# A change to a kernel

A Trainium2 kernel in raw Bass. Each change is traced through the code before it is run; then its result is given, and at the end why.

## The inputs

From the reference program:

~~~python
kernel_name = 'mk_early_fusion_d1_tok_img2048_r4_7557e0'
~~~

The reference program's inputs, by name, type and shape:

~~~text
x: float32 [64, 64, 64, 2]
txt: float32 [64, 77, 512]
L0_tok_A: float32 [64, 64, 64, 2]
L0_tok_B: float32 [64, 64, 2]
L0_tok_log_dt: float32 [64, 1]
L0_attn_w_qkv: float32 [768, 512]
L0_attn_b_qkv: float32 [768]
L0_attn_w_out: float32 [512, 512]
L0_attn_b_out: float32 [512]
L0_ffn_weight: float32 [512, 512]
L0_ffn_bias: float32 [512]
~~~

## The kernel

This version passes the check below. Parts that the changes do not touch are left out, as marked.

~~~python
# ... lines 1 to 3 stand in the diff
from concourse import mybir
F32 = mybir.dt.float32
F16 = mybir.dt.float16
I32 = mybir.dt.int32
ALU = mybir.AluOpType
ACT = mybir.ActivationFunctionType
AX = mybir.AxisListType
P = 128
B, TK, TT, D = 64, 64, 77, 512
S = TK + TT
NS, L = 64, 512
G, R, HD = 8, 4, 16
KB = D // P
EPS = 1e-5
LN_SCALE = 1024.0
PAIRS = B // 2
TILE = 94
NT = 2 * S // TILE
# ... lines 22 to 27 stand in the diff
def sliding(nc, ctx):
    def sb(name, shape, dt):
        return ctx.enter_context(nc.sbuf_tensor(name, shape, dt))
    def pb(name, shape, dt=F32):
        return ctx.enter_context(nc.psum_tensor(name, shape, dt))
    def sem(name):
        return ctx.enter_context(nc.semaphore(name))
    return sb, pb, sem
def constants_and_weights(nc, T, wq_t, bqk_t, bv_row, wo_t, b_out, wf_t, b_ffn):
    with ExitStack() as ctx:
        sb, pb, sem = sliding(nc, ctx)
# ... lines 39 to 43 left out
        bv = sb("bv_raw", [P, P], F32)
# ... lines 45 to 53 left out
        with nc.Block() as block:
            @block.sync
            def _(sp):
                sp.dma_start(wq[:], wq_t.rearrange("(m p) c -> p m c", p=P)).then_inc(loaded, 16)
                sp.dma_start(wo[:], wo_t).then_inc(loaded, 16)
                sp.dma_start(wf[:], wf_t.rearrange("(m p) o -> p m o", p=P)).then_inc(loaded, 16)
                sp.dma_start(bqk[:], bqk_t).then_inc(loaded, 16)
                sp.dma_start(bv[:], bv_row.partition_broadcast(P)).then_inc(loaded, 16)
                sp.dma_start(T.bo[:], b_out.partition_broadcast(P)).then_inc(loaded, 16)
                sp.dma_start(T.bf[:], b_ffn.partition_broadcast(P)).then_inc(loaded, 16)
                sp.wait_ge(loaded, 16 * 7)
            @block.gpsimd
            def _(pool):
                n = [0]
                def step(ins):
                    n[0] += 1
                    ins.then_inc(consts, 1)
                    pool.wait_ge(consts, n[0])
                def keep_within(ap, pattern, width):
                    step(pool.affine_select(out=ap, in_=ap, compare_op=ALU.is_ge, fill=0.0, base=0,
                                            pattern=[[-a, c] for a, c in pattern], channel_multiplier=1))
                    step(pool.affine_select(out=ap, in_=ap, compare_op=ALU.is_ge, fill=0.0, base=width - 1,
# ... lines 76 to 81 stand in the diff
                step(pool.tensor_copy(T.ident16[:], T.ident[:]))
                step(pool.memset(T.group_mask[:], 1.0))
                keep_within(T.group_mask[:], [[HD, G]], HD)
                step(pool.memset(T.rem_select[:], 0.0))
                for piece in range(2):
                    v = T.rem_select[:].rearrange("p (g t) -> p g t", g=G)
                    step(pool.affine_select(out=v, in_=v, compare_op=ALU.not_equal, fill=NEG, base=-G * piece,
                                            pattern=[[-1, G], [0, REM]], channel_multiplier=1))
                for parity in range(2):
                    step(pool.memset(T.ones_half[:, parity], 0.0))
                    step(pool.memset(T.ones_half[:, parity, HD * parity:HD * parity + HD], 1.0))
                step(pool.memset(T.minus_half[:], -0.5))
                step(pool.memset(T.ones128[:], 1.0))
                step(pool.memset(T.sign[0:64], 1.0))
                step(pool.memset(T.sign[64:128], -1.0))
                step(pool.memset(T.unit_block[:], 0.0))
                step(pool.tensor_copy(T.unit_block[0:64, :], T.ident[0:64, 0:64]))
                for par in range(2):
                    step(pool.memset(T.v_pad[par][:], 0.0))
                    step(pool.memset(T.qs[par][64:MROWS], 0.0))
                    step(pool.memset(T.ks_max[par][64:MROWS], 0.0))
                    step(pool.memset(T.ks_exp[par][64:MROWS], 0.0))
                    step(pool.memset(T.ks_exp[par][64:66], NEG))
                pool.wait_ge(reduced, 4)
                pool.partition_all_reduce(tot[:, 0:2], red[:, 0:2], P, bass.bass_isa.ReduceOp.max).then_inc(total, 1)
                pool.partition_all_reduce(tot[:, 2:3], red[:, 2:3], P, bass.bass_isa.ReduceOp.add).then_inc(total, 1)
                pool.partition_all_reduce(tot[:, 3:4], red[:, 3:4], P, bass.bass_isa.ReduceOp.max).then_inc(total, 1)
            @block.vector
            def _(dve):
                n = [0]
                def step(ins):
                    n[0] += 1
                    ins.then_inc(chain, 1)
                    dve.wait_ge(chain, n[0])
# ... lines 116 to 118 left out
                dve.tensor_reduce(red[:, 2:3], wf[:], AX.XY, ALU.add, apply_absolute_value=True).then_inc(reduced, 1)
                step(dve.tensor_reduce(sc[:, 0:1], bqk[:], AX.X, ALU.max, apply_absolute_value=True))
                step(dve.tensor_reduce(sc[:, 1:2], bv[:], AX.X, ALU.max, apply_absolute_value=True))
# ... lines 122 to 124 left out
                step(dve.scalar_tensor_tensor(sc[:, 2:3], tot[:, 0:1], float(D), tot[:, 3:4], ALU.mult, ALU.add))
# ... lines 126 to 158 left out
            def _(act):
                act.wait_ge(chain, 9)
                act.activation(T.wq[:, 0].rearrange("p f m c -> p (f m c)"), wq[:].rearrange("p f c -> p (f c)"), ACT.Copy,
                               scale=T.c_wq[:, 0:1]).then_inc(hi_ready, 1)
                act.activation(T.wo[:, 0], wo[:], ACT.Copy, scale=T.c_wo[:, 0:1]).then_inc(hi_ready, 1)
def state_space_kernel(nc, T, hk, c_t, a_t, b_t, log_dt):
    NC_ = 2
    ITERS = NS // (HC * NC_)
    with ExitStack() as ctx:
        sb, pb, sem = sliding(nc, ctx)
# ... lines 169 to 173 left out
        rr = [sb(f"residual{c}", [P, HC, P], F32) for c in range(NC_)]
# ... lines 175 to 182 left out
        half = sb("half_step", [P, NS + HC * NC_], F32)
# ... lines 184 to 211 left out
        with nc.Block() as block:
            @block.sync
            def _(sp):
                sp.dma_start(half[:, 0:NS], log_dt.partition_broadcast(P)).then_inc(loaded0, 16)
                sp.dma_start(bcol[:], b_t).then_inc(loaded0, 16)
# ... lines 217 to 223 left out
                def load_c(it, c):
                    sp.dma_start(craw[c][:], c_t[:, bass.ds(it * (HC * NC_) + HC * c, HC), :]).then_inc(c_loaded[c], 16)
# ... lines 226 to 232 left out
                with sp.Fori(0, ITERS - 1) as it:
# ... lines 234 to 236 left out
                    for c in range(NC_):
                        sp.wait_ge(by_act[c], value(ACT_EV, it, "c_t"))
# ... lines 239 to 250 left out
            def _(pool):
                with pool.Fori(0, ITERS) as it:
                    for c in range(NC_):
                        pool.wait_ge(a_loaded[c], it * 48 + 48)
                        pool.wait_ge(small_ready[c], it + 1)
                        pool.tensor_tensor(raw[c][:], raw[c][:], small[c][:, 0:2, :].unsqueeze(3).broadcast_to([P, 2, HC, NS]),
                                           ALU.mult).then_inc(by_pool[c], 1)
                        pool.wait_ge(by_pool[c], value(POOL_EV, it, "half_a"))
                        pool.tensor_tensor(mh[c][:].rearrange("p h (t j) -> p t h j", t=2), raw[c][:],
                                           T.ident[:].rearrange("p (t j) -> p t j", t=2).unsqueeze(2).broadcast_to([P, 2, HC, NS]),
                                           ALU.add).then_inc(by_pool[c], 1)
                        pool.wait_ge(by_pool[c], value(POOL_EV, it, "m_back"))
            @block.tensor
            def _(pe):
# ... lines 265 to 345 left out
            def _(dve):
# ... lines 347 to 349 left out
                dve.tensor_scalar(half[:, 0:NS], half[:, 0:NS], 0.5, None, ALU.mult).then_inc(const_dve, 1)
                dve.wait_ge(const_dve, 1)
                dve.tensor_tensor(hb[:, 0:NS], half[:, 0:NS], bcol[:], ALU.mult).then_inc(const_dve, 1)
# ... lines 353 to 360 left out
                with dve.Fori(0, ITERS) as it:
# ... lines 362 to 367 left out
                    def bank(c):
                        return pq[c][:, 0:2, :].rearrange("p a (b j) -> p (a b) j", j=P)
                    for c in range(NC_):
# ... lines 371 to 373 left out
                        dve.reciprocal(al[c][:, 1, :], al[c][:, 0, :]).then_inc(by_dve[c], 1)
                        wd(c, "alpha")
                        dve.tensor_scalar(al[c][:, 2, :], al[c][:, 1, :], -1.0, None, ALU.mult).then_inc(by_dve[c], 1)
# ... lines 377 to 381 left out
                        dve.tensor_tensor(yy[c][:], rr[c][:], heads(T.ident[:]), ALU.add).then_inc(by_dve[c], 1)
                    for k in range(1, DOUBLINGS):
                        for c in range(NC_):
                            wp(c, f"r{k}")
                            wd(c, "y_first" if k == 1 else f"r{k - 1}")
                            dve.tensor_tensor(yy[c][:], yy[c][:], bank(c), ALU.add).then_inc(by_dve[c], 1)
                            if k == DOUBLINGS - 1:
                                wd(c, f"r{k}")
                                dve.tensor_tensor(yy[c][:], yy[c][:], al[c][:, 1, :].unsqueeze(2).broadcast_to([P, HC, P]),
                                                  ALU.mult).then_inc(by_dve[c], 1)
                    for c in range(NC_):
                        wp(c, "inverse")
                        dve.scalar_tensor_tensor(nx[c][:, :, 0:P], bank(c), 2.0, heads(T.ident[:]), ALU.mult, ALU.subtract).then_inc(by_dve[c], 1)
                        wa(c, "d_t2")
                        dve.tensor_tensor(dt_[c][:], dt_[c][:], heads(T.ident[:]), ALU.subtract).then_inc(by_dve[c], 1)
                    for c in range(NC_):
                        wp(c, "x_first")
                        dve.tensor_tensor(nx[c][:, :, P:P + 1], small[c][:, 2, :].unsqueeze(2), pq[c][:, :, 0:1], ALU.add).then_inc(by_dve[c], 1)
# ... lines 400 to 415 left out
            def _(act):
                act.wait_ge(loaded0, 32)
                act.activation(half[:, 0:NS], half[:, 0:NS], ACT.Exp).then_inc(const_act, 1)
# ... lines 419 to 424 left out
                def iteration(it, first):
# ... lines 426 to 435 left out
                    for k in range(DOUBLINGS - 1):
                        for c in range(NC_):
# ... lines 438 to 440 left out
                            act.copy(rr[c][:], pa[c][:]).then_inc(by_act[c], 1)
# ... lines 442 to 444 left out
                    for c in range(NC_):
                        act.wait_ge(c_loaded[c], it * 16 + 16)
                        act.activation(ct[c][:], craw[c][:], ACT.Copy, scale=T.sign[:, 0:1]).then_inc(by_act[c], 1)
# ... lines 448 to 458 left out
class Pair:
    def __init__(self, turn, off):
        self.turn, self.off, self.par = turn, off, off % 2
    def at(self, a, c=0):
        return a * self.off + c if self.turn is None else self.turn * (2 * a) + (a * self.off + c)
    def half(self, a, c=0):
        return a * (self.off // 2) + c if self.turn is None else self.turn * a + (a * (self.off // 2) + c)
# ... lines 466 to 468 left out
        return self.turn is not None or 0 <= self.off < PAIRS
    def first(self):
        return self.turn is None and self.off == 0
# ... lines 472 to 477 stand in the diff
    def parse(text):
        return [(w.split(".")[0], int(w.split(".")[1]) if "." in w else 0) for w in text.split()]
    even = parse("PV1a T1.0 RELOAD LOAD T1.1 PV1b T1.2 PV1 QK.0 REC1 QK.1 INV1 QKP.0 LN2Y.0 OUT1 QK.2 QKP.1 LN2P.0 QK.3 QKP.2 LN2Y.1 QK.4 QKP.3 LN2P.1 "
                 "PV0a QKP.4 QKMOVE LN2Y.2 T2.0 PV0b LN2P.2 T2.1 MP PV0 BF.0 REC0 T2.2 INV0 "
                 "BF.1 MT MMOVE OUT0 BF.2 F.0 STORE.0 F.1 STORE.1 F.2 STORE.2")
    odd = parse("PV1a LN1S.0 PV1b V.0 LN1S.1 PV1 BO.0 REC1 V.1 INV1 LN1S.2 Oa.0 LN1 OUT1 O.0 BO.1 LN1Y.0 Oa.1 O.1 LN1P.0 LN2S.0 LN1Y.1 PV0a BO.2 PV0b "
                "LN1P.1 MP LN2S.1 PV0 Oa.2 LN1Y.2 REC0 INV0 MT MMOVE O.2 LN1P.2 LN2S.2 OUT0 LN2")
    out = []
    for rest in (even, odd):
        total = sum(WEIGHT.get(kind, 0) for kind, _ in rest)
        placed, now = [], 0
        for i, step in enumerate(rest):
            now += WEIGHT.get(step[0], 0)
            placed.append((now / total, 1, i, step))
# ... lines 492 to 497 stand in the diff
STEPS = schedule()
PSUM_USERS = ("T1", "T2", "QK", "F", "V", "O", "MT")
PER_PAIR = {"T1": NT, "T2": NT, "QK": R + 1, "F": NT, "V": 2, "O": NT, "MT": 2}
SHIFT = {"T1": 1, "QK": 1, "V": 1, "O": -1, "T2": -2, "F": -2}
USES = [(kind, k if kind != "MT" else (b + 1) % 2, SHIFT[kind] if kind != "MT" else (b + 1) // 2)
        for b in range(2) for kind, k in STEPS[b] if kind in PSUM_USERS]
def bank_of(kind, k):
    return next(i for i, u in enumerate(USES) if u[0] == kind and u[1] == k) % 2
def bank_before(slot, kind, k):
    at = next(i for i, u in enumerate(USES) if u[0] == kind and u[1] == k)
    for back in range(4):
        uses = [(i, u) for i, u in enumerate(USES) if i % 2 == at % 2 and (back > 0 or i < at)]
# ... lines 510 to 514 left out
def blocks(nc, T, h_text, hk, out):
    scratch = nc.dram_tensor("stack_scratch", (2, P, 2, 2 * R * S + 2 * S), F16).ap()
    QC = 2 * R * S
    with ExitStack() as ctx:
        sb, pb, sem = sliding(nc, ctx)
        hx = sb("h_rows", [TILE, NT, D], F32)
        hr = sb("h_again", [TILE, NT, D], F32)
        h2 = sb("h_after_attention", [TILE, NT, D], F32)
        yn2 = [sb(f"normed2_{i}", [TILE, D], F32) for i in range(2)]
        xp = {w: sb(f"normed_pieces{w}", [TILE, NT, 2, D], F16) for w in (1, 2)}
        xt = {w: sb(f"normed_t{w}", [P, 2, KB, 2 * S], F16) for w in (1, 2)}
        st = {w: sb(f"ln_stats{w}", [TILE, NT, 6], F32) for w in (1, 2)}
        mv = {w: sb(f"ln_mean_var{w}", [TILE, NT, 2], F32) for w in (1, 2)}
        ve = {w: sb(f"ln_var_eps{w}", [TILE, NT], F32) for w in (1, 2)}
        rs = {w: sb(f"ln_rstd{w}", [TILE, NT], F32) for w in (1, 2)}
        yq = [sb(f"qk_f32_{i}", [P, 2 * S], F32) for i in range(2)]
# ... lines 531 to 541 stand in the diff
        gen = [pb(f"p_gen{i}", [P, 512]) for i in range(2)]
        psc = [pb(f"p_scores{i}", [P, 512]) for i in range(2)]
        pst = [pb(f"p_scores_t{i}", [P, 512]) for i in range(2)]
        pso = pb("p_attn_out", [P, 512])
        psd = pb("p_row_sums", [P, 512])
# ... lines 547 to 552 left out
        ln_rs = {w: sem(f"ln{w}_rstd_ready") for w in (1, 2)}
        yn_ready = {w: sem(f"ln{w}_normed") for w in (1, 2)}
        hi_ready = {w: sem(f"ln{w}_hi_ready") for w in (1, 2)}
        lo_ready = {w: sem(f"ln{w}_lo_ready") for w in (1, 2)}
# ... lines 557 to 563 stand in the diff
        spilled = [sem(f"stack_written{i}") for i in range(2)]
        stacked_exp = [sem(f"stack_exp_loaded{i}") for i in range(2)]
        stacked = [sem(f"stack_loaded{i}") for i in range(2)]
        k_rem_ready = sem("k_rem_ready")
        s_done = sem("scores_computed")
        s_max = sem("scores_maxed")
        mp_step = sem("max_piece_step")
# ... lines 571 to 576 stand in the diff
        o_hi = sem("attn_hi_ready")
        o_lo = sem("attn_lo_ready")
        def normed(w, k, p):
            return hx[:, k, :] if w == 1 else yn2[(k + p.par) % 2][:]
        def gen16(kind, k):
            return gen[bank_of(kind, k)][:].bitcast(F16)
# ... lines 583 to 590 left out
        def steps(slot):
            for b in range(2):
                for kind, k in STEPS[b]:
# ... lines 594 to 597 left out
                    elif kind.startswith("PV1") or kind in ("REC1", "INV1", "OUT1"):
                        p, bb = slot.plus(b - 1), (b + 1) % 2
                    elif kind in ("T1", "QK", "QKP", "QKMOVE", "V"):
                        p = slot.plus(1)
                    elif kind in ("LN1S", "LN1", "LN1Y", "LOAD") or kind == "LN1P":
# ... lines 603 to 610 left out
            def at(src, b, t0, n):
                return src[bass.ds(p.at(2, b), 1), t0:t0 + n, :]
# ... lines 613 to 620 left out
        with nc.Block() as block:
            @block.sync
            def _(sp):
                def emit(slot):
                    for kind, k, p, b in steps(slot):
                        if kind == "LOAD":
                            if not p.first():
                                sp.wait_ge(lo_ready[1], p.at(NT))
                            for dst, src in h_parts(hx, p):
                                sp.dma_start(dst, src).then_inc(h_loaded, 16)
                        elif kind == "RELOAD":
                            if not p.first():
                                sp.wait_ge(taken["O"], p.at(NT))
                            for dst, src in h_parts(hr, p):
                                sp.dma_start(dst, src).then_inc(h_reloaded, 16)
                        elif kind == "QKMOVE":
# ... lines 637 to 639 left out
                            sp.wait_ge(spilled[p.par], p.half(16, 16))
                            src = scratch[p.par].rearrange("(g d) l c -> l d g c", g=G)
                            for j in range(4):
                                rows = slice(HD * j, HD * j + HD)
                                sp.dma_start(T.qs[p.par][rows, :, :], src[j % 2, :, :, 0:QC]).then_inc(stacked[p.par], 16)
                                sp.dma_start(T.ks_max[p.par][rows, :, :], src[j // 2, :, :, QC:]).then_inc(stacked[p.par], 16)
                            for j in range(4):
                                sp.dma_start(T.ks_exp[p.par][HD * j:HD * j + HD, :, :], src[j // 2, :, :, QC:]).then_inc(stacked_exp[p.par], 16)
                        elif kind == "MMOVE":
                            sp.wait_ge(taken["MT"], p.at(2, b + 1))
# ... lines 650 to 652 left out
                        elif kind == "STORE":
                            sp.wait_ge(taken["F"], p.at(NT, k + 1))
                            dst = out.rearrange("(q b) t d -> q (b t) d", b=2)[bass.ds(p.at(1), 1)]
                            sp.dma_start(dst[:, TILE * k:TILE * k + TILE, :].rearrange("q t d -> t q d"), h2[:, k:k + 1, :]).then_inc(out_stored[k], 16)
# ... lines 657 to 660 left out
            def _(pe):
                def free_bank(slot_pair, kind, k):
                    shift = SHIFT[kind] if kind != "MT" else 1 - k
                    before = bank_before(slot_pair.plus(-shift), kind, k)
                    if before:
                        pe.wait_ge(taken[before[0]], before[2].at(PER_PAIR[before[0]], before[1] + 1))
                def emit(slot):
                    for kind, k, p, b in steps(slot):
# ... lines 669 to 677 left out
                        elif kind == "QK":
                            pe.wait_ge(taken["T1"], p.at(NT, NT))
# ... lines 680 to 687 left out
                        elif kind == "V":
                            pe.wait_ge(taken["T1"], p.at(NT, NT))
                            pe.wait_ge(x_rem_ready, p.at(2, k + 1))
                            free_bank(p, kind, k)
                            bank = gen[bank_of(kind, k)]
                            for part in range(2):
                                n = 0
                                for f in range(KB):
                                    for lx, lw in ((0, 0), (1, 0), (0, 1)):
                                        if part == 0:
                                            dst, lhs = bank[:, 0:P], xt[1][:, lx, f, S * k:S * k + P]
                                        else:
                                            dst = bank[0:G * REM, P:2 * P]
# ... lines 701 to 704 left out
                        elif kind in ("Oa", "O"):
                            if kind == "Oa":
                                pe.wait_ge(o_hi, p.at(4, 4))
                                pe.wait_ge(o_lo, p.at(4, 4))
# ... lines 709 to 715 left out
                        elif kind == "F":
                            pe.wait_ge(taken["T2"], p.at(NT, k + 1))
# ... lines 718 to 725 left out
                        elif kind == "S":
                            if k == 0 and b == 0:
                                pe.wait_ge(stacked[p.par], p.half(16 * 8, 16 * 8))
# ... lines 729 to 732 left out
                            for j, tile in enumerate(tiles):
                                if what == "main":
                                    r, g = tile
                                    lhs = T.qs[p.par][0:MROWS, g, R * S * b + S * r:R * S * b + S * r + P]
                                    dst = psc[k % 2][:, S * j:S * j + S]
# ... lines 738 to 752 left out
                        elif kind == "E":
                            h, g = E_UNITS[k]
                            if k == 0:
                                pe.wait_ge(taken["MT"], p.at(2, b + 1))
                                pe.wait_ge(k_rem_ready, p.at(2, b + 1))
                            if k == 1 and b == 0:
                                pe.wait_ge(stacked_exp[p.par], p.half(16 * 4, 16 * 4))
                            if k == 1:
                                pe.wait_ge(m_stacked, p.at(64, 32 * b + 32))
                            if not (p.first() and b == 0 and k < 2):
                                pe.wait_ge(e_exp, p.at(2 * NEU, NEU * b + k - 1))
                            c0 = R * S * b + 2 * S * h
                            if g < G:
                                ins = pe.matmul(pst[k % 2][:, 0:2 * S], T.ks_exp[p.par][0:MROWS, g, S * b:S * b + P],
                                                T.qs[p.par][0:MROWS, g, c0:c0 + 2 * S], start=True, stop=True)
                            else:
                                dst = pst[k % 2][0:G * REM, 0:2 * S]
                                for n, (lk, lq) in enumerate(((0, 0), (0, 1), (1, 0), (1, 1))):
                                    pe.matmul(dst, kr[p.par][b][:, lk].rearrange("p g t -> p (g t)"), qn[p.par][:, lq, c0:c0 + 2 * S],
                                              start=(n == 0), stop=False)
                                ins = pe.matmul(dst, T.rem_select[:], mt[:].rearrange("p r t -> p (r t)")[:, 2 * S * h:2 * S * h + 2 * S],
                                                start=False, stop=True)
                            ins.then_inc(e_done, 1)
# ... lines 776 to 802 stand in the diff
                def emit(slot):
                    for kind, k, p, b in steps(slot):
                        if kind == "QK":
                            act.wait_ge(done["QK"], p.at(R + 1, k + 1))
                            if not (p.first() and k < 2):
                                act.wait_ge(q_hi, p.at(R + 1, k - 1))
                                act.wait_ge(q_lo, p.at(R + 1, k - 1))
                            act.activation(yq[k % 2 if p.par == 0 else (k + 1) % 2][:], gen[bank_of(kind, k)][:, 0:2 * S], ACT.Identity,
                                           bias=T.bq[:, k:k + 1], scale=T.f_qkv[:, 0:1]).then_inc(taken["QK"], 1)
                        elif kind == "QKMOVE":
                            act.wait_ge(taken["T1"], p.at(NT, NT))
                            if not p.first():
                                act.wait_ge(done["V"], p.at(2))
                            for bb in range(2):
                                src = xt[1][:, :, :, S * bb + P:S * bb + S].rearrange("p l f t -> p (l f) t").unsqueeze(2)
                                act.copy(xr[bb][:].rearrange("p x (g t) -> p x g t", g=G),
                                         src.broadcast_to([P, 2 * KB, G, REM])).then_inc(x_rem_ready, 1)
                        elif kind == "E":
                            h, g = E_UNITS[k]
                            act.wait_ge(e_done, p.at(2 * NEU, NEU * b + k + 1))
# ... lines 823 to 830 stand in the diff
                            if not p.first():
                                act.wait_ge(done[f"T{w}"], p.at(NT, k - NT + 1))
                            act.copy(xp[w][:, k, 0, :], normed(w, k, p)).then_inc(hi_ready[w], 1)
                        elif kind in ("OUT0", "OUT1"):
                            k = int(kind[3])
                            act.wait_ge(oy_ready, p.at(4, 2 * b + k + 1))
                            if not (p.turn is None and p.off < 2) and b == 0 and k == 0:
                                act.wait_ge(done["O"], p.at(NT, -NT))
                            act.copy(ot[p.par][:, 0, 2 * k:2 * k + 2, S * b:S * b + S],
                                     oy[k][:].rearrange("p (r t) -> p r t", r=2)).then_inc(o_hi, 1)
                slots(act, emit)
            @block.gpsimd
            def _(pool):
                def emit(slot):
                    for kind, k, p, b in steps(slot):
                        if kind in ("LN1", "LN2"):
                            w = int(kind[2])
                            pool.wait_ge(ln_ve[w], p.at(1, 1))
                            pool.tensor_tensor(rs[w][:], ve[w][:], T.minus_half[0:TILE, 0:NT], ALU.pow).then_inc(ln_rs[w], 1)
                        elif kind in ("LN1P", "LN2P"):
                            w = int(kind[2])
                            pool.wait_ge(hi_ready[w], p.at(NT, k + 1))
                            pool.tensor_tensor(xp[w][:, k, 1, :], normed(w, k, p), xp[w][:, k, 0, :],
                                               ALU.subtract).then_inc(lo_ready[w], 1)
                        elif kind == "BF":
                            pool.wait_ge(yn_ready[2], p.at(NT, k + 1))
                            pool.tensor_tensor(h2[:, k, :], h2[:, k, :], T.bf[0:TILE], ALU.add).then_inc(bias_added[2], 1)
                        elif kind == "BO":
                            pool.wait_ge(h_reloaded, p.at(16 * H_PARTS, 16 * H_PARTS))
                            pool.tensor_tensor(hr[:, k, :], hr[:, k, :], T.bo[0:TILE], ALU.add).then_inc(bias_added[1], 1)
                        elif kind == "QKP":
                            pool.wait_ge(q_hi, p.at(R + 1, k + 1))
                            y = yq[k % 2 if p.par == 0 else (k + 1) % 2][:]
                            if k < R:
                                view = lambda l: qn[p.par][:, l, 0:QC].rearrange("p (b r t) -> p b r t", b=2, r=R)[:, :, k, :]
                                y = y.rearrange("p (b t) -> p b t", b=2)
                            else:
                                view = lambda l: qn[p.par][:, l, QC:]
                            pool.tensor_tensor(view(1), y, view(0), ALU.subtract).then_inc(q_lo, 1)
                        elif kind == "QKMOVE":
                            pool.wait_ge(q_lo, p.at(R + 1, R + 1))
                            if not (p.turn is None and p.off < 2):
                                pool.wait_ge(e_done, p.at(2 * NEU, -2 * NEU))
                            for bb in range(2):
                                for l in range(2):
# ... lines 876 to 881 stand in the diff
                            view = lambda l: ot[p.par][:, l, 2 * k:2 * k + 2, S * b:S * b + S]
                            pool.tensor_tensor(view(1), oy[k][:].rearrange("p (r t) -> p r t", r=2), view(0), ALU.subtract).then_inc(o_lo, 1)
                slots(pool, emit)
            @block.vector
            def _(dve):
                def emit(slot):
                    for kind, k, p, b in steps(slot):
                        if kind in ("LN1S", "LN2S"):
# ... lines 890 to 893 left out
                            else:
                                dve.wait_ge(taken["O"], p.at(NT, k + 1))
# ... lines 896 to 898 left out
                        elif kind in ("LN1", "LN2"):
# ... lines 900 to 906 left out
                            dve.tensor_scalar(ve[w][:], mv[w][:, :, 1], EPS, LN_SCALE ** -2, ALU.add, ALU.mult).then_inc(ln_ve[w], 1)
                        elif kind in ("LN1Y", "LN2Y"):
# ... lines 909 to 914 left out
                            dve.tensor_scalar(normed(w, k, p), src[:, k, :], mv[w][:, k, 0:1], rs[w][:, k:k + 1],
                                              ALU.subtract, ALU.mult).then_inc(yn_ready[w], 1)
                        elif kind in ("T1", "T2"):
                            w = int(kind[1])
                            dve.wait_ge(done[kind], p.at(NT, k + 1))
                            if not p.first() and k == 0:
                                if w == 1:
                                    dve.wait_ge(done["V"], p.at(2))
                                else:
                                    dve.wait_ge(done["F"], p.at(NT))
                            dve.tensor_copy(xt[w][:, :, :, TILE * k:TILE * k + TILE],
                                            gen16(kind, k)[:, 0:2 * KB * TILE].rearrange("p (l f t) -> p l f t", l=2, f=KB)).then_inc(taken[kind], 1)
                        elif kind == "QKP":
                            dve.wait_ge(taken["QK"], p.at(R + 1, k + 1))
                            if k == 0 and not (p.turn is None and p.off < 2):
                                dve.wait_ge(spilled[p.par], p.half(16))
                                dve.wait_ge(e_done, p.at(2 * NEU, -2 * NEU))
                                dve.wait_ge(k_rem_ready, p.at(2, -2))
                            y = yq[k % 2 if p.par == 0 else (k + 1) % 2][:]
                            if k < R:
                                dst = qn[p.par][:, 0, 0:QC].rearrange("p (b r t) -> p b r t", b=2, r=R)[:, :, k, :]
                                y = y.rearrange("p (b t) -> p b t", b=2)
                            else:
                                dst = qn[p.par][:, 0, QC:]
                            dve.tensor_copy(dst, y).then_inc(q_hi, 1)
                        elif kind == "V":
# ... lines 941 to 956 stand in the diff
                            if not p.first():
                                dve.wait_ge(out_stored[k], p.at(16))
                            dve.scalar_tensor_tensor(h2[:, k, :], gen[bank_of(kind, k)][0:TILE, :], T.f_out[0:TILE, 0:1], hr[:, k, :],
                                                     ALU.mult, ALU.add).then_inc(taken["O"], 1)
                        elif kind == "F":
                            dve.wait_ge(done["F"], p.at(NT, k + 1))
                            dve.wait_ge(bias_added[2], p.at(NT, k + 1))
                            dve.scalar_tensor_tensor(h2[:, k, :], gen[bank_of(kind, k)][0:TILE, :], T.f_ffn[0:TILE, 0:1], h2[:, k, :],
                                                     ALU.mult, ALU.add).then_inc(taken["F"], 1)
                        elif kind == "S":
# ... lines 967 to 972 left out
                        elif kind == "MP":
                            dve.wait_ge(s_max, p.at(2 * NSU, NSU * (b + 1)))
                            if not (p.first() and b == 0):
                                dve.wait_ge(done["MT"], p.at(2, b))
                            dve.tensor_scalar(mp[:, :, 0, :], mx[:], -1.0 / NEG, None, ALU.mult).then_inc(mp_step, 1)
                            dve.wait_ge(mp_step, p.at(4, 2 * b + 1))
                            dve.scalar_tensor_tensor(mp[:, :, 1, :], mx[:], -1.0 / NEG, mp[:, :, 0, :], ALU.mult, ALU.subtract).then_inc(mp_step, 1)
                        elif kind == "MT":
                            dve.wait_ge(done["MT"], p.at(2, b + 1))
                            if not (p.first() and b == 0):
                                dve.wait_ge(m_stacked, p.at(64, 32 * b))
                                dve.wait_ge(e_done, p.at(2 * NEU, NEU * b - NEU + G + 2))
                            ps = gen16(kind, b)
                            dve.tensor_copy(mt[:, :, 0:P], ps[0:2 * G, 0:P * R].rearrange("p (r t) -> p r t", r=R))
                            dve.tensor_copy(mt[:, :, P:S], ps[0:2 * G, P * R:P * R + P].rearrange("p (r t) -> p r t", r=R)[:, :, 32 - REM:32]).then_inc(taken["MT"], 1)
                        elif kind in ("PV0", "PV1"):
                            k = int(kind[2])
                            dve.wait_ge(pv_done, p.at(4, 2 * b + k + 1))
                            dve.reciprocal(dinv[k][:, 0:TILE], psd[:, 0:TILE])
                        elif kind in ("REC0", "REC1"):
                            k = int(kind[3])
                            dve.reciprocal(dinv[k][:, TILE:2 * TILE], psd[:, TILE:2 * TILE])
                        elif kind in ("INV0", "INV1"):
                            k = int(kind[3])
                            dve.reciprocal(dinv[k][:, 2 * TILE:2 * S], psd[:, 2 * TILE:2 * S]).then_inc(d_inv, 1)
                            dve.wait_ge(d_inv, p.at(4, 2 * b + k + 1))
                            if not (p.first() and b == 0):
                                dve.wait_ge(o_lo, p.at(4, 2 * b + k - 1))
                            dve.tensor_tensor(oy[k][:], pso[:, 0:2 * S], dinv[k][:], ALU.mult).then_inc(oy_ready, 1)
                slots(dve, emit)
class Tiles:
    pass
def fusion_kernel(nc, c_t, txt, a_t, b_t, log_dt, wq_t, bqk_t, bv_row, wo_t, b_out, wf_t, b_ffn, out):
    hk = nc.dram_tensor("kernel_tokens", (B, TK, D), F32).ap()
    with ExitStack() as ctx:
        sb, _, _ = sliding(nc, ctx)
        T = Tiles()
        T.ident = sb("ident", [P, P], F32)
        T.ident16 = sb("ident16", [P, P], F16)
        T.ones128 = sb("ones128", [P, P], F32)
        T.sign = sb("sign", [P, 1], F32)
        T.unit_block = sb("unit_block", [P, 64], F32)
# ... lines 1015 to 1021 stand in the diff
        T.wf = sb("wf_t", [P, KB, D], F16)
        T.bq = sb("bq", [P, R + 1], F32)
        T.bv = sb("bv", [P, P], F32)
        T.bv_rem = sb("bv_rem", [P, P], F32)
        T.bo = sb("bo", [P, D], F32)
        T.bf = sb("bf", [P, D], F32)
        T.c_wq, T.c_wo, T.c_b = sb("c_wq", [P, 1], F32), sb("c_wo", [P, 1], F32), sb("c_b", [P, 1], F32)
        T.f_qkv, T.f_out = sb("f_qkv", [P, 1], F32), sb("f_out", [P, 1], F32)
        T.f_exp, T.f_ffn = sb("f_exp", [P, 1], F32), sb("f_ffn", [P, 1], F32)
# ... lines 1031 to 1037 stand in the diff
def laid_out(i):
    w, b = i["L0_attn_w_qkv"], i["L0_attn_b_qkv"]
    wq = w[:D].reshape(G, R, HD, D).transpose(3, 1, 0, 2).reshape(D, R * P)
    bq = b[:D].reshape(G, R, HD).transpose(0, 2, 1).reshape(P, R)
    return {
        "c_t": i["x"].transpose(3, 2, 1, 0).reshape(2 * NS, NS, B),
        "txt": i["txt"],
        "a_t": i["L0_tok_A"].transpose(1, 3, 0, 2),
        "b_t": i["L0_tok_B"].transpose(2, 1, 0).reshape(2 * NS, NS),
        "log_dt": i["L0_tok_log_dt"].reshape(NS),
        "wq_t": np.concatenate([wq, w[D:].T], axis=1),
        "bqk_t": np.concatenate([bq, b[D:D + P].reshape(P, 1)], axis=1),
        "bv": b[D + P:],
        "wo_t": i["L0_attn_w_out"].reshape(D, G, R, HD).transpose(1, 3, 2, 0).reshape(P, R, D),
        "b_out": i["L0_attn_b_out"],
        "wf_t": i["L0_ffn_weight"].T,
        "b_ffn": i["L0_ffn_bias"],
    }
def kernel(**inputs):
    import concourse.bacc as _bacc
    from concourse.bass_utils import run_bass_kernel_spmd as _run
# ... lines 1059 to 1066 left out
~~~

## The check

Each version is built for the chip and then run in the instruction-level simulator with its race detector on. The run must end, and the outputs must be finite and agree with the reference within bounds. A version can fail by a data race, a semaphore race, a deadlock, NaN or inf, wrong values, a read of memory that it has not written, or a refusal by the build. The simulator fills memory that was never written with NaN and refuses most reads of bytes that still belong to an earlier tile.

## Change 1, to the kernel above

~~~diff
--- before.py
+++ after.py
@@ -1,3 +1,4 @@
+import math
 from contextlib import ExitStack
 import concourse.bass as bass
 import numpy as np
@@ -22,6 +23,7 @@
 REM = S - P
 MROWS = 96
 NEG = -32768.0
+PROB_LOG_SCALE = 10 * math.log(2.0)
 DOUBLINGS = 6
 SQUARINGS = 8
 HC = 4
@@ -76,6 +78,8 @@
                                             pattern=pattern, channel_multiplier=-1))
                 step(pool.memset(T.rem_mask[:], 1.0))
                 keep_within(T.rem_mask[:].rearrange("p (g d) -> p g d", g=G), [[REM, G], [0, HD]], REM)
+                step(pool.tensor_copy(T.rem_mask16[:], T.rem_mask[:]))
+                step(pool.memset(T.log_scale[:], PROB_LOG_SCALE))
                 step(pool.memset(T.ident[:], 0.0))
                 step(pool.affine_select(out=T.ident[:], in_=T.ident[:], compare_op=ALU.not_equal, fill=1.0, base=0,
                                         pattern=[[-1, P]], channel_multiplier=1))
@@ -472,6 +476,7 @@
 S_MAIN = [(r, g) for r in range(R) for g in range(G)]
 S_UNITS = [("main", S_MAIN[i:i + 3]) for i in range(0, len(S_MAIN), 3)] + [("rem", list(range(G))[i:i + 3]) for i in range(0, G, 3)]
 E_UNITS = [(h, g) for h in range(2) for g in [G] + list(range(G))]
+NP32 = 3
 NSU, NEU = len(S_UNITS), len(E_UNITS)
 WEIGHT = {"T1": 5, "T2": 5, "QK": 15, "F": 18, "V": 14, "Oa": 13, "O": 13, "PV0a": 11, "PV0b": 11, "PV0": 10, "PV1a": 11, "PV1b": 11, "PV1": 10}
 def schedule():
@@ -492,6 +497,7 @@
         at_max = next(at for at, _, _, (kind, _) in placed if kind == "MP")
         placed += [(at_max * k / NSU, 0, k, ("S", k)) for k in range(NSU)]
         placed += [(SPAN_E[0] + (SPAN_E[1] - SPAN_E[0]) * k / NEU, 2, k, ("E", k)) for k in range(NEU)]
+        placed += [((SPAN_E[0] + (SPAN_E[1] - SPAN_E[0]) * k / NEU) + 0.03, 3, k, ("EL", k)) for k in range(NEU)]
         out.append([step for *_, step in sorted(placed, key=lambda x: x[:3])])
     return out
 SPAN_E = (0.04, 0.97)
@@ -531,11 +537,14 @@
         qn = [sb(f"qk_pieces{i}", [P, 2, QC + 2 * S], F16) for i in range(2)]
         xr = [sb(f"x_rem{i}", [P, 2 * KB, G * REM], F16) for i in range(2)]
         kr = [[sb(f"k_rem{i}_{b}", [P, 2, G, REM], F16) for b in range(2)] for i in range(2)]
-        vr = [[sb(f"v_rem{i}_{b}", [P, P], F32) for b in range(2)] for i in range(2)]
+        vr = [[sb(f"v_rem{i}_{b}", [P, 2, P], F16) for b in range(2)] for i in range(2)]
+        v32 = sb("v_f32", [P, P], F32)
+        vr32 = sb("v_rem_f32", [P, P], F32)
         mx = sb("row_max", [P, R + 1, G], F32)
         mp = sb("row_max_pieces", [P, R + 1, 2, G], F16)
         mt = sb("row_max_t", [2 * G, R, S], F16)
-        pt = [sb(f"probs_t{i}", [P, G + 1, R * S], F32) for i in range(2)]
+        p32 = [sb(f"probs_f32_{i}", [P, 2 * S], F32) for i in range(NP32)]
+        pt = [sb(f"probs_t{i}", [P, 2, G + 1, R * S], F16) for i in range(2)]
         dinv = [sb(f"row_sum_inv{i}", [P, 2 * S], F32) for i in range(2)]
         oy = [sb(f"attn_out_f32_{i}", [P, 2 * S], F32) for i in range(2)]
         ot = [sb(f"attn_out_t{i}", [P, 2, R, 2 * S], F16) for i in range(2)]
@@ -557,7 +566,7 @@
         bias_added = {w: sem(f"bias{w}_added") for w in (1, 2)}
         done = {k: sem(f"{k.lower()}_computed") for k in PSUM_USERS}
         taken = {k: sem(f"{k.lower()}_evacuated") for k in PSUM_USERS}
-        v_rem = sem("v_rem_scaled")
+        v_step = sem("v_step")
         x_rem_ready = sem("x_rem_ready")
         q_hi = sem("qk_hi_ready")
         q_lo = sem("qk_lo_ready")
@@ -571,6 +580,7 @@
         m_stacked = sem("max_stacked")
         e_done = sem("scores_t_computed")
         e_exp = sem("probs_ready")
+        e_lo = sem("probs_lo_ready")
         pv_done = sem("attn_out_computed")
         d_inv = sem("row_sum_inverted")
         oy_ready = sem("attn_out_normed")
@@ -776,27 +786,32 @@
                         elif kind[0:2] == "PV":
                             h = int(kind[2])
                             if kind.endswith("a"):
-                                pe.wait_ge(e_exp, p.at(2 * NEU, NEU * b + (G + 1) * (h + 1)))
+                                pe.wait_ge(e_lo, p.at(2 * NEU, NEU * b + (G + 1) * (h + 1)))
                                 pe.wait_ge(taken["V"], p.at(2, b + 1))
                                 if not (p.first() and b == 0 and h == 0):
                                     pe.wait_ge(oy_ready, p.at(4, 2 * b + h))
                             cols = slice(2 * S * h, 2 * S * h + 2 * S)
                             if kind[3:]:
                                 parity = "ab".index(kind[3])
-                                for q in range(G // 2):
-                                    rows = slice(32 * q, 32 * q + 32)
-                                    pe.matmul(pso[rows, 0:2 * S], T.v_pad[p.par][:, b, parity, rows], pt[b][:, 2 * q + parity, cols],
-                                              start=(parity == 0), stop=False, skip_group_check=True)
-                                for q in range(G // 2):
-                                    rows = slice(32 * q, 32 * q + 32)
-                                    pe.matmul(psd[rows, 0:2 * S], T.ones_half[:, parity, :], pt[b][:, 2 * q + parity, cols],
-                                              start=(parity == 0), stop=False, skip_group_check=True)
+                                for n, (lv, lp) in enumerate(((0, 0), (1, 0), (0, 1))):
+                                    for q in range(G // 2):
+                                        rows = slice(32 * q, 32 * q + 32)
+                                        pe.matmul(pso[rows, 0:2 * S], T.v_pad[p.par][:, b, lv, parity, rows], pt[b][:, lp, 2 * q + parity, cols],
+                                                  start=(parity == 0 and n == 0), stop=False, skip_group_check=True)
+                                for lp in range(2):
+                                    for q in range(G // 2):
+                                        rows = slice(32 * q, 32 * q + 32)
+                                        pe.matmul(psd[rows, 0:2 * S], T.ones_half[:, parity, :], pt[b][:, lp, 2 * q + parity, cols],
+                                                  start=(parity == 0 and lp == 0), stop=False, skip_group_check=True)
                             else:
-                                probs = pt[b][0:G * REM, G, cols]
-                                pe.matmul(psd[:, 0:2 * S], T.rem_mask[0:G * REM, :], probs, start=False, stop=True,
-                                          skip_group_check=True)
-                                pe.matmul(pso[:, 0:2 * S], vr[p.par][b][0:G * REM, :], probs, start=False, stop=True,
-                                          skip_group_check=True).then_inc(pv_done, 1)
+                                rr = slice(0, G * REM)
+                                for lp in range(2):
+                                    pe.matmul(psd[:, 0:2 * S], T.rem_mask16[rr, :], pt[b][rr, lp, G, cols], start=False, stop=(lp == 1),
+                                              skip_group_check=True)
+                                for n, (lv, lp) in enumerate(((0, 0), (1, 0), (0, 1))):
+                                    ins = pe.matmul(pso[:, 0:2 * S], vr[p.par][b][rr, lv, :], pt[b][rr, lp, G, cols], start=False, stop=(n == 2),
+                                                    skip_group_check=True)
+                                ins.then_inc(pv_done, 1)
                 slots(pe, emit)
             @block.scalar
             def _(act):
@@ -823,8 +838,12 @@
                             if k in (0, G + 1) and not p.first():
                                 act.wait_ge(pv_done, p.at(4, 2 * b - 4 + h + 1))
                             rows = P if g < G else G * REM
-                            act.activation(pt[b][0:rows, g, 2 * S * h:2 * S * h + 2 * S], pst[k % 2][0:rows, 0:2 * S], ACT.Exp,
-                                           scale=T.f_exp[0:rows, 0:1]).then_inc(e_exp, 1)
+                            if not (p.first() and b == 0 and k < NP32):
+                                act.wait_ge(e_lo, p.at(2 * NEU, NEU * b + k - NP32 + 1))
+                            for dst in (p32[k % NP32][0:rows, :], pt[b][0:rows, 0, g, 2 * S * h:2 * S * h + 2 * S]):
+                                ins = act.activation(dst, pst[k % 2][0:rows, 0:2 * S], ACT.Exp, scale=T.f_exp[0:rows, 0:1],
+                                                     bias=T.log_scale[0:rows, 0:1])
+                            ins.then_inc(e_exp, 1)
                         elif kind in ("LN1P", "LN2P"):
                             w = int(kind[2])
                             act.wait_ge(yn_ready[w], p.at(NT, k + 1))
@@ -876,6 +895,12 @@
                                     src = qn[p.par][:, l, QC + S * bb + P:QC + S * bb + S].unsqueeze(1).broadcast_to([P, G, REM])
                                     ins = pool.tensor_tensor(kr[p.par][bb][:, l], src, T.group_mask[:].unsqueeze(2).broadcast_to([P, G, REM]), ALU.mult)
                                 ins.then_inc(k_rem_ready, 1)
+                        elif kind == "EL":
+                            h, g = E_UNITS[k]
+                            rows = P if g < G else G * REM
+                            pool.wait_ge(e_exp, p.at(2 * NEU, NEU * b + k + 1))
+                            view = lambda l: pt[b][0:rows, l, g, 2 * S * h:2 * S * h + 2 * S]
+                            pool.tensor_tensor(view(1), p32[k % NP32][0:rows, :], view(0), ALU.subtract).then_inc(e_lo, 1)
                         elif kind in ("OUT0", "OUT1"):
                             k = int(kind[3])
                             pool.wait_ge(o_hi, p.at(4, 2 * b + k + 1))
@@ -941,16 +966,25 @@
                             dve.wait_ge(done["V"], p.at(2, k + 1))
                             if not (p.turn is None and p.off < 2):
                                 dve.wait_ge(pv_done, p.at(4, 2 * k - 8 + 2))
+                            if not (p.first() and k == 0):
+                                dve.wait_ge(taken["V"], p.at(2, k))
                             bank = gen[bank_of(kind, k)]
+                            rr = slice(0, G * REM)
+                            dve.scalar_tensor_tensor(v32[:], bank[:, 0:P], T.f_qkv[:, 0:1], T.bv[:], ALU.mult, ALU.add)
+                            dve.scalar_tensor_tensor(vr32[rr, :], bank[rr, P:2 * P], T.f_qkv[rr, 0:1], T.rem_mask[rr, :],
+                                                     ALU.mult, ALU.mult).then_inc(v_step, 1)
+                            dve.wait_ge(v_step, p.at(6, 3 * k + 1))
+                            half = lambda ap, parity: ap.rearrange("p (q e d) -> p q e d", e=2, d=HD)[:, :, parity, :]
+                            padded = lambda l, parity: half(T.v_pad[p.par][:, k, l, parity, :], parity)
                             for parity in range(2):
-                                view = lambda ap: ap.rearrange("p (q e d) -> p q e d", e=2, d=HD)[:, :, parity, :]
-                                dve.scalar_tensor_tensor(view(T.v_pad[p.par][:, k, parity, :]), view(bank[:, 0:P]), T.f_qkv[:, 0:1], view(T.bv[:]),
-                                                         ALU.mult, ALU.add)
-                            rr = slice(0, G * REM)
-                            dve.scalar_tensor_tensor(vr[p.par][k][rr, :], bank[rr, P:2 * P], T.f_qkv[rr, 0:1], T.rem_mask[rr, :],
-                                                     ALU.mult, ALU.mult).then_inc(v_rem, 1)
-                            dve.wait_ge(v_rem, p.at(2, k + 1))
-                            dve.tensor_tensor(vr[p.par][k][rr, :], vr[p.par][k][rr, :], T.bv_rem[rr, :], ALU.add).then_inc(taken["V"], 1)
+                                dve.tensor_copy(padded(0, parity), half(v32[:], parity))
+                            dve.tensor_tensor(vr32[rr, :], vr32[rr, :], T.bv_rem[rr, :], ALU.add).then_inc(v_step, 1)
+                            dve.wait_ge(v_step, p.at(6, 3 * k + 2))
+                            for parity in range(2):
+                                dve.tensor_tensor(padded(1, parity), half(v32[:], parity), padded(0, parity), ALU.subtract)
+                            dve.tensor_copy(vr[p.par][k][rr, 0, :], vr32[rr, :]).then_inc(v_step, 1)
+                            dve.wait_ge(v_step, p.at(6, 3 * k + 3))
+                            dve.tensor_tensor(vr[p.par][k][rr, 1, :], vr32[rr, :], vr[p.par][k][rr, 0, :], ALU.subtract).then_inc(taken["V"], 1)
                         elif kind == "O":
                             dve.wait_ge(done["O"], p.at(NT, k + 1))
                             dve.wait_ge(bias_added[1], p.at(NT, k + 1))
@@ -1015,7 +1049,9 @@
         T.group_mask = sb("group_mask", [P, G], F32)
         T.rem_mask = sb("rem_mask", [P, P], F32)
         T.rem_select = sb("rem_select", [2 * G, G * REM], F16)
-        T.ones_half = sb("ones_half", [P, 2, 32], F32)
+        T.rem_mask16 = sb("rem_mask16", [P, P], F16)
+        T.ones_half = sb("ones_half", [P, 2, 32], F16)
+        T.log_scale = sb("log_scale", [P, 1], F32)
         T.minus_half = sb("minus_half", [P, NT], F32)
         T.wq = sb("wq_t", [P, 2, KB, 6, P], F16)
         T.wo = sb("wo_t", [P, 2, R, D], F16)
@@ -1031,7 +1067,7 @@
         T.qs = [sb(f"q_stack{i}", [MROWS, G, 2 * R * S], F16) for i in range(2)]
         T.ks_max = [sb(f"k_stack_max{i}", [MROWS, G, 2 * S], F16) for i in range(2)]
         T.ks_exp = [sb(f"k_stack_exp{i}", [MROWS, G, 2 * S], F16) for i in range(2)]
-        T.v_pad = [sb(f"v_pad{i}", [P, 2, 2, P], F32) for i in range(2)]
+        T.v_pad = [sb(f"v_pad{i}", [P, 2, 2, 2, P], F16) for i in range(2)]
         constants_and_weights(nc, T, wq_t, bqk_t, bv_row, wo_t, b_out, wf_t, b_ffn)
         state_space_kernel(nc, T, hk, c_t, a_t, b_t, log_dt)
         blocks(nc, T, txt, hk, out)
~~~

### Trace

1. The hunks in order:
- Import: `math`.
- Constants: `PROB_LOG_SCALE`, 10·ln 2.
- Pool constants: copy into `T.rem_mask16`, memset of `T.log_scale`.
- `NP32 = 3`.
- `schedule`: `("EL", k)` entries, 0.03 after each `E`.
- Buffers: `vr` becomes two fp16 pieces; new `v32`, `vr32`; three `p32` tiles of [P, 282] F32; `pt` becomes [P, 2, 5, 564] F16.
- Semaphores: `v_step` replaces `v_rem`; new `e_lo`.
- PE `PV`: waits on `e_lo`; three products into `pso`, two into `psd`.
- ACT `E`: a new wait, and two Exp writes, to `p32[k % NP32]` and to `pt` piece 0.
- Pool `EL`: writes `pt` piece 1, increments `e_lo`.
- DVE `V`: rebuilt around `v32`, `vr32`, `v_step`.
- Tiles: `rem_mask16`, fp16 `ones_half`, `log_scale`, reshaped `v_pad`.

2. Constants. `T.rem_mask16` is copied after `keep_within(T.rem_mask...)`, and each `step` makes Pool wait on `consts`, so the mask is complete first. `T.log_scale` is written in the same block. Both are allocated under those names in `fusion_kernel`. Is a probability of 1024 a problem in fp16? exp(0 + 10·ln 2) is 1024, well inside fp16, and the factor appears in both `pso` and `psd`, so the ratio cancels it. `ones_half` holds 0 and 1, exact in fp16. Closed.

3. Space. `pt` was 5·564·4 = 11280 bytes per tile and is now 2·5·564·2 = 11280. `v_pad` was 4·128·4 = 2048 and is 8·128·2 = 2048. `vr` stays at 512. Growth is `p32` 3·1128 = 3384, `v32` and `vr32` 1024, `rem_mask16` 256, `log_scale` 4, less 128 for `ones_half`. That is about 4.5 KiB; the total cannot be formed because allocations are left out.

4. DVE `V`. Each trip increments `v_step` twice explicitly and needs three counts: the `vr32` mask multiply, the `bv_rem` add, and the `vr` hi copy. That is three, so six a pair, matching `p.at(6, 3 * k + 3)`. For k=0 the waits are 1, 2, 3; for k=1 they are 4, 5, 6. `v32` is written before the first counted instruction on the same strict FIFO engine, and the readers wait for that later instruction. The `padded(0, parity)` copies come before the counted `bv_rem` add, and `padded(1, ...)` reads them after count 2. `vr` piece 0 is read after count 3. Does the next trip overwrite `v32` early? `dve.wait_ge(taken["V"], p.at(2, k))` waits for the last instruction of the previous trip. The unwritten halves of `v_pad` were zeroed by `pool.memset(T.v_pad[par][:], 0.0)`, which covers the new shape. Closed.

5. PE `PV`. `start` holds only for parity 0 and n = 0 (or lp = 0), on disjoint 32-row quadrants, so the zero region cleared is one quadrant of the bank, as the Trainium skill's PSUM page describes. In `pso`, n = 0 runs for both q before n = 1, and each later product adds. With G // 2 = 4, the quadrants are rows 0, 32, 64 and 96. The remainder matmuls cover 128 rows without `start`. Operands are all fp16 in SBUF. `pv_done` is raised by the last `pso` matmul; the `psd` ones precede it in program order and matmuls complete in order. Closed.

6. Unit count. G = 8, since `G, R, HD = 8, 4, 16`. `E_UNITS` is 2 × ([8] + 0..7), so NEU = 18, and `G + 1` = 9 units per half. `p32` slots for k = 0..17 run 0, 1, 2, ..., and k = 17 uses slot 17 % 3 = 2. Since 18 is a multiple of 3, the slot sequence continues without a break into the next batch.

7. ACT reuse of `p32`. The question is whether `act.wait_ge(e_lo, p.at(2 * NEU, NEU * b + k - NP32 + 1))` covers the previous use.
- First pair, b=0, k=3: the wait is 1, so unit 0, slot 0, has been read.
- k=10, slot 1: the wait is 8, units 0..7, and unit 7 used slot 1.
- b=1, k=0, slot 0: the wait is 18 − 2 = 16, units 0..15 of b=0; unit 15 is the last with slot 0. Covered.
- b=1, k=2, slot 2: the wait is 18, so unit 17 is read.
- Next pair, b=0, k=0: the wait is 36 − 2 = 34, units up to index 33, which is b=1 unit 15, slot 0. Covered.
`EL` is the only incrementer and runs in order on Pool. Closed at every boundary.

8. Two Exp writes and one increment. `e_exp` rises on the second activation only; the first writes `p32`. The ScalarE queue is strict FIFO by the Trainium skill's PSUM page, but that page speaks of issue. Both are engine instructions of the same shape, streaming through one pipeline, and the second is counted on completion. `pst` is likewise freed by PE's `e_exp` wait, after both reads. Both activations read the same bank, and PE does not write it until `e_exp` reaches k − 1. Bias is F32 [rows, 1] from SBUF, legal.

9. `pt` reuse. ACT at k in (0, G+1) waits for `pv_done` of the same half in the previous pair. For b=0, k=9, h=1: `p.at(4, -2)`, which is that pair's b=0 second half. Pool's write of piece 1 follows `e_exp` of the same unit, so it is behind the same wait. PE reads both pieces after `e_lo` ≥ NEU·b + 9(h+1), which implies `e_exp`. `e_lo` for half 0 counts units 0..8, whose h is 0. Closed.

10. Pool `EL`. The reads are SBUF only (`p32`, `pt` piece 0), so the PSUM ban does not apply. Rows are 128, or G·REM = 8·13 = 104 for the remainder; PE reads `slice(0, 104)` for that unit, so no unwritten partition enters. Can one Pool instruction's partitions depend on another core's? The operation is lane-wise, so no.

11. Deadlock. `E` k waits for `EL` k−3. On Pool, `EL` k−3 sits at 0.04 + 0.93(k−3)/18 + 0.03, while `E` k sits 3·0.0517 = 0.155 after `E` k−3; so `EL` k−3 is 0.125 ahead of it. `PV0a` needs `EL` 8 at 0.483. Its even position is (11+15+11+10+75+11)/223 = 0.60, and the odd one 123/170 = 0.72. `PV1a` needs `EL` 17 of the previous list, at 0.04 + 0.93·17/18 + 0.03 = 0.948, inside that list. Pool steps ahead of an `EL`, such as `OUT1` and `QKMOVE`, stand at their list positions, and what they wait for precedes them. `QKMOVE` waits for `e_done` of an older pair. No cycle appears.

12. Names and dispatch. `"EL"` is caught by none of the printed branches of `steps` ahead of the default; lines 594 to 597 and 603 to 610 are left out, so how it gets its pair is not shown. `E` itself goes through the same unprinted default. PE, ACT and DVE have no `EL` branch, and `kind == "E"` does not match it. `v_rem` has no remaining printed use.

13. Weighing. No printed line yields a fault. The riskiest new access is the `p32` rewrite across a batch boundary, closed by the `e_lo` wait because NEU = 18 is divisible by 3. What remains is the 4.5 KiB of growth and the unprinted parts of `steps`. The forecast is a pass.

Verdict before the run: it passes the check (chance of passing: 80 in 100).

### Result

The version was refused by the build.

~~~text
AssertionError: ran out of SBUF while allocating tensor attn_out_t1 (dt.float16[128, 2, 4, 282]); need 4512B, have 1248B (base=228096, top=229344)
  line 1101, in kernel: fusion_kernel(nc, *args)
  line 1073, in fusion_kernel: blocks(nc, T, txt, hk, out)
  line 550, in blocks: ot = [sb(f"attn_out_t{i}", [P, 2, R, 2 * S], F16) for i in range(2)]
  line 32, in sb: return ctx.enter_context(nc.sbuf_tensor(name, shape, dt))
~~~

## Trying a fix

The build stops at the allocation of `attn_out_t1`: `ot` needs 2·4·282·2 = 4512 bytes per partition and 1248 are left, so 3264 are missing. The change converts `pt`, `vr` and `v_pad` at equal size, but adds three `p32` tiles of 1128 bytes, `v32` and `vr32` of 512 each, and small constants. The repair must release at least 3264 bytes. One `p32` tile instead of three gives back 2256. `v32` and `vr32` are touched by DVE alone while `dinv[0]` is idle: `V.0` and `V.1` lie after the even list's `INV0` and before the odd list's `PV0`. Placing both in its first 256 columns gives back 1024, together 3280. A single `ot` would not do, since `OUT0` writes the next pair before `O` reads the current one.

~~~diff
--- before.py
+++ after.py
@@ -477,5 +477,5 @@
 S_UNITS = [("main", S_MAIN[i:i + 3]) for i in range(0, len(S_MAIN), 3)] + [("rem", list(range(G))[i:i + 3]) for i in range(0, G, 3)]
 E_UNITS = [(h, g) for h in range(2) for g in [G] + list(range(G))]
-NP32 = 3
+NP32 = 1
 NSU, NEU = len(S_UNITS), len(E_UNITS)
 WEIGHT = {"T1": 5, "T2": 5, "QK": 15, "F": 18, "V": 14, "Oa": 13, "O": 13, "PV0a": 11, "PV0b": 11, "PV0": 10, "PV1a": 11, "PV1b": 11, "PV1": 10}
@@ -539,6 +539,4 @@
         kr = [[sb(f"k_rem{i}_{b}", [P, 2, G, REM], F16) for b in range(2)] for i in range(2)]
         vr = [[sb(f"v_rem{i}_{b}", [P, 2, P], F16) for b in range(2)] for i in range(2)]
-        v32 = sb("v_f32", [P, P], F32)
-        vr32 = sb("v_rem_f32", [P, P], F32)
         mx = sb("row_max", [P, R + 1, G], F32)
         mp = sb("row_max_pieces", [P, R + 1, 2, G], F16)
@@ -547,4 +545,5 @@
         pt = [sb(f"probs_t{i}", [P, 2, G + 1, R * S], F16) for i in range(2)]
         dinv = [sb(f"row_sum_inv{i}", [P, 2 * S], F32) for i in range(2)]
+        v32, vr32 = dinv[0][:, 0:P], dinv[0][:, P:2 * P]
         oy = [sb(f"attn_out_f32_{i}", [P, 2 * S], F32) for i in range(2)]
         ot = [sb(f"attn_out_t{i}", [P, 2, R, 2 * S], F16) for i in range(2)]
@@ -969,4 +968,6 @@
                             if not (p.first() and k == 0):
                                 dve.wait_ge(taken["V"], p.at(2, k))
+                            if not p.first():
+                                dve.wait_ge(oy_ready, p.at(4, -3))
                             bank = gen[bank_of(kind, k)]
                             rr = slice(0, G * REM)
@@ -986,4 +987,5 @@
                             dve.wait_ge(v_step, p.at(6, 3 * k + 3))
                             dve.tensor_tensor(vr[p.par][k][rr, 1, :], vr32[rr, :], vr[p.par][k][rr, 0, :], ALU.subtract).then_inc(taken["V"], 1)
+                            dve.wait_ge(taken["V"], p.at(2, k + 1))
                         elif kind == "O":
                             dve.wait_ge(done["O"], p.at(NT, k + 1))
~~~

The 3280 bytes released exceed the 3264 missing, by only 16 before padding. The `oy_ready` wait puts `V` behind the last read of `dinv[0]`, and the closing `taken["V"]` wait puts `PV0` behind the last read of `vr32`. With one `p32`, `E` k waits for `EL` k−1, which stands about 0.022 earlier in the list, so no cycle arises. The left-out pairing in `steps`, and any race that the refusal hid, remain as risks. Chance of passing: 80 in 100.

The patched version passed the check.

The run confirms that the release of 3280 bytes is enough and that the race detector accepts the sharing of `dinv[0]`; the patched version was not run on a chip. The patch cures the fault. It gives up the three-deep `p32` rotation: ACT can no longer write ahead while Pool subtracts. With the closing `taken["V"]` wait, the older one at the head of `V` is redundant. No run tested the added waits alone.

## Why change 1 failed

Every tile alive at the same time counts against a partition, and those of `T` stay alive while `blocks` runs. Those of `T` sum to 90,676 bytes and those of `blocks` to 124,656, together 215,332 before rounding. The Trainium skill's SBUF page leaves about 208 KiB, about 212,800 bytes, after the DMA scratch. Before the change the sum was 210,792, which fitted; with the patch it is 212,052.

On a chip. The build refuses this version, so no program exists and nothing reaches a chip.

The trace in hindsight. Step 3 went wrong: "the total cannot be formed because allocations are left out". It assumed that omitted allocations live on into `blocks`. Those of `constants_and_weights` and `state_space_kernel` sit under their own `with ExitStack() as ctx`, released on return. Every tile counted in the sum is printed, in the code or in the diff's context: `T.ident` through `T.v_pad`, and `hx` through `ot`. Their sum is over the limit by about 2,500 even before rounding. Step 3's growth figure was nearly right, and step 13 repeated it as a leftover doubt without comparing it to the limit. Its sentence "No printed line yields a fault" is therefore false: the printed allocations alone overflow.

Steps 1 and 3 also give `pt` five groups and 11,280 bytes a tile. With G = 8 there are nine groups, as step 6 itself implies, and each tile takes 2·9·564·2 = 20,304 bytes. Its size does not change, so the slip left the growth intact, but it would have ruined the total. Two smaller slips did no harm: step 4 first says that a trip increments `v_step` twice, where the code does so three times, as that step then counts, and step 5 says "both q" where `G // 2` gives four.

To carry over. When a change adds SBUF buffers to a kernel built on nested `ExitStack` scopes, first separate, for each scope that the change enlarges, the tiles alive while it is open from those already released, then sum the live ones in bytes against the roughly 208 KiB usable per partition.
